# A change to a kernel

A Trainium2 kernel in raw Bass. Each change is traced through the code before it is run; then its result is given, and at the end why.

## The inputs

From the reference program:

~~~python
kernel_name = 'mk_hybrid_d1_jaxref_r8_485be2'
~~~

The reference program's inputs, by name, type and shape:

~~~text
L0_attn_a_x: float32 [16, 256, 128]
L0_attn_a_w_qkv: float32 [128, 384]
L0_attn_a_w_out: float32 [128, 128]
L0_attn_a_head_scales: float32 [8]
L0_attn_b_Wq: float32 [128, 128]
L0_attn_b_Wk: float32 [128, 128]
L0_attn_b_Wv: float32 [128, 128]
L0_ffn_Wr: float32 [8, 128]
L0_ffn_br: float32 [8]
L0_ffn_W1: float32 [8, 512, 128]
L0_ffn_b1: float32 [8, 512]
L0_ffn_W2: float32 [8, 128, 512]
L0_ffn_b2: float32 [8, 128]
L0_ffn_gamma: float32 [128]
L0_ffn_beta: float32 [128]
~~~

## The kernel

This version passes the check below. Parts that the changes do not touch are left out, as marked.

~~~python
from contextlib import ExitStack
import numpy as np
import concourse.bass as bass
from concourse import mybir
F32 = mybir.dt.float32
BF16 = mybir.dt.bfloat16
I32 = mybir.dt.int32
U32 = mybir.dt.uint32
ACT = mybir.ActivationFunctionType
ALU = mybir.AluOpType
AX = mybir.AxisListType
P = 128
B = 16
T = 256
QC = T // P
NT = B * QC
F = 512
FC = F // P
E = 8
TILE = 256
NJ = (2 * B * T + E * (TILE - 1)) // TILE
SLOTS = 3
WCOLS = F + FC * P + FC + P
EPS = 1e-5
MASKED = -1.0e30
PIPE = 8
RING = 3
REGION = B * T + TILE
SPARE = NJ - 2 * B * T // TILE
ROW = P + 2
PAIRS = 2 * B * T
COMBINE, NORM, PROJECT, STACK, MAXIMA, EXPS, LAST = range(7)
OUTPUT, ROUTE, SEND = (7, 6), (8, 7), 8
STAGES = 9
FIRST = 3
STAGES_OF = (PIPE, PIPE + 1)
assert NJ % SLOTS == 0
BANK = [dict(mxT=0, oT=1, lnT=0, tT=0, qk=1, lg=0, v=0, onT=0, pr=0, rank=0),
        dict(mxT=0, lnT=0, v=0, qk=1, tT=0, lg=0, oT=0, oT2=1, rank=1)]
LAYERS = [
    dict(H=8, hd=16, causal=True, products=6, ones=96, groups=2,
         stack=[(0, 0, 2, 1, 2), (1, 0, 1, 1, 2), (1, 1, 1, 1, 2), (0, 0, 2, 2, 1), (1, 2, 1, 1, 1),
                (1, 0, 1, 1, 1)]),
# ... lines 44 to 50 left out
    def __init__(self, i, a, c):
        self.i, self.a, self.c = i, a, c
    def __add__(self, n):
        return At(self.i, self.a, self.c + n)
    def __sub__(self, n):
        return At(self.i, self.a, self.c - n)
    def __mul__(self, n):
        return At(self.i, self.a * n, self.c * n)
    def __floordiv__(self, n):
        assert self.a % n == 0
        return At(self.i, self.a // n, self.c // n)
    __radd__, __rmul__ = __add__, __mul__
class Waiting:
    def __init__(self, engine, semaphore):
        self.engine, self.semaphore = engine, semaphore
    def wait_ge(self, name, n, apart=False):
        if isinstance(n, At):
            assert n.c >= 1, (name, n.a, n.c)
            n = val(n)
            if apart:
                n = self.engine.to_reg(n)
                self.engine.wait_ge(self.semaphore("consts_made"), 1)
            self.engine.wait_ge(self.semaphore(name), n)
        elif n > 0:
            self.engine.wait_ge(self.semaphore(name), n)
def val(n):
    if not isinstance(n, At):
        return n
    return n.i * n.a + n.c if n.c else n.i * n.a
def ds(n, size):
    return bass.ds(val(n), size)
def score_banks(layer, g):
    heads = [4 * g + j for j in range(4)]
    if layer["causal"]:
        return [("wide", heads[0:2]), ("wide", heads[2:4]), ("narrow", heads)]
    return [(c, heads[2 * i:2 * i + 2]) for c in range(QC) for i in range(2)]
def build(nc, x_in, w_a, w_o, wq_t, w_b, hs_in, wr, br, wall, gamma, beta, consts, counts, id_in, pads, out):
    with ExitStack() as ctx:
        def sb(name, shape, dt=F32):
            return ctx.enter_context(nc.sbuf_tensor(name, shape, dt))
        def pb(name):
            return ctx.enter_context(nc.psum_tensor(name, [P, 512], F32))
        scr = [nc.dram_tensor(f"scr{i}", (2, 3, P, T), BF16).ap() for i in range(RING)]
        xs = nc.dram_tensor("xs", (E * REGION + SPARE * TILE, ROW), F32).ap()
        ys = nc.dram_tensor("ys", (PAIRS + (E + SPARE) * TILE, P), F32).ap()
        x = sb("x", [P, NT, P])
        t = sb("t", [P, NT, P])
        cst = sb("cst", [P, 5, P])
        cnt = sb("cnt", [P, 2 * E + NJ])
        identb = sb("identb", [P, P], BF16)
        halfm = sb("halfm", [P, 2, QC])
        minusb = sb("minusb", [P, P], BF16)
        maskm_w = sb("maskm_w", [P, 2, 2, P], BF16)
        maskm_n = sb("maskm_n", [P, 4, P], BF16)
        maske_w = sb("maske_w", [P, 2, 2, P], BF16)
        maske_n = sb("maske_n", [P, 4, P], BF16)
        earlier = sb("earlier", [P, P], BF16)
        onesb = sb("onesb", [P, P], BF16)
# ... lines 109 to 116 left out
        gam = sb("gam", [P, QC, P])
        bet = sb("bet", [P, QC, P])
# ... lines 119 to 127 left out
        qst = sb("qst", [P, RING, 16, T], BF16)
        kst = sb("kst", [P, RING, 16, T], BF16)
# ... lines 130 to 134 left out
        on = sb("on", [P, RING, QC, P])
# ... lines 136 to 160 left out
        t_exp_i = sb("t_exp_i", [P, NJ], I32)
        t_row_i = sb("t_row_i", [P, NJ], I32)
        pad_row = sb("pad_row", [P, E], I32)
        wsl = sb("wsl", [P, SLOTS, WCOLS])
        xt = sb("xt", [P, SLOTS, QC, ROW])
        idw = sb("idw", [P, SLOTS, QC, 2])
        xT = prob[:, 1, :, :].rearrange("p k (a t) -> p (k a) t", a=2)[:, 0:SLOTS, :]
        hT = prob[:, 0, 0:FC // 2, :].rearrange("p k (a t) -> p (k a) t", a=2)
        ysum = sb("ysum", [P, SLOTS, QC, P])
        yt = sb("yt", [P, SLOTS, QC, P])
        yg = sb("yg", [P, RING, 2, QC, P])
        r = sb("r", [P, RING, QC, P])
        pS = [pb("score0"), pb("score1")]
        pM = [pb("max0"), pb("max1")]
        pO = [pb("attn0"), pb("attn1")]
        pX = [pb("misc0"), pb("misc1")]
        pH = [pS[0], pS[1], pM[0], pM[1]]
        pXT, pY = pO[0], pO[1]
        sems = {}
        def s_(name):
            if name not in sems:
                sems[name] = ctx.enter_context(nc.semaphore(name))
            return sems[name]
        for name in """consts_in x_in proj_in weights_in bf_made consts_made filled wq_ps wq_made ones_set spare_in
            c_sum c_add c_stats1 c_stats c_eps c_rstd c_bias c_norm c_gam c_bet c_x
            n_stats1 n_stats n_eps n_rstd n_bias ln_ready lnT_ps lnT_sb qk_ps part1 less1 part2 less2 part3 v_ps v_sb
            max_ps max_read mxT_ps m_hi m_lo exp_ps exp_done av_done o_sb oT_ps rden_done on_done onT_ps onT_sb
            pr_ps x_ready t_stats1 t_stats t_eps t_rstd t_bias t_ready tT_ps tT_sb lg_ps lg_done mx8_done ix8_done
            ixf_done diff e_done oh_done ohb_done den_done w0_done w1_done rank_ps place_done rank_read pick_done
            placed_done index_done id_done chain tiles_known pads_in xT_ps xT_sb idw_done h_ps h_act h_dve y_ps
            ysum_sb yt_sb out_w""".split():
            s_(name)
        for name in "y_in scr_w st_in m_in t_cp scat w_in xt_in y_out".split():
            for i in range(RING):
                s_(f"{name}{i}")
        block = ctx.enter_context(nc.Block())
        def steps(eng, stages, step):
            for s in range(stages):
                step(s, s, [k for k in range(stages) if 0 <= s - k < B])
            with eng.engine.Fori(0, (B - stages) // RING) as i:
                for u in range(RING):
                    step(At(i, RING, stages + u), stages + u, list(range(stages)))
            for s in range(after_loop(stages), B + stages - 1):
                step(s, s, [k for k in range(stages) if 0 <= s - k < B])
        def after_loop(stages):
            return B - (B - stages) % RING
        def attention_steps(eng, li, step):
            early = 1 - li
            steps(eng, STAGES_OF[li], lambda s, m, on_: step(s + early, m + early, [k + early for k in on_]))
        def nth(b, slot, li):
            return (b - slot) // RING + 1 + li * len(range(slot, B, RING))
        def sent(b, slot, li):
            return nth(b, slot, li) * 64
        def tok(b):
            return ds(b * QC, QC)
        def tile_of(a, b, c):
            return a[:, ds(b * QC + c, 1), :].rearrange("p a d -> p (a d)")
        CN, LN, TN = 0, 1, 2
        def dve_stats(src, which, slot):
            for c in range(QC):
                ins = nc.vector.bn_stats(stats[:, which, c, :], src(c))
            return ins
        def dve_mean_var(which, slot):
            for c in range(QC):
                ins = nc.vector.bn_aggr(mv[:, which, slot, c, :], stats[:, which, c, :])
            return ins
        def dve_eps(dve, which, pre, v, slot):
            dve.wait_ge(pre + "_stats", v)
            nc.vector.tensor_scalar(rstd[:, which, slot, :, 0], mv[:, which, slot, :, 1], EPS, None, ALU.add)\
                .then_inc(s_(pre + "_eps"), 1)
        def pool_rstd(pool, which, pre, v, slot):
            pool.wait_ge(pre + "_eps", v)
            half = halfm[:, which, :] if isinstance(which, slice) else halfm[:, 0, :]
            nc.gpsimd.tensor_tensor(rstd[:, which, slot, :, 1], rstd[:, which, slot, :, 0], half, ALU.pow)\
                .then_inc(s_(pre + "_rstd"), 1)
        def dve_bias(dve, which, pre, v, slot):
            dve.wait_ge(pre + "_rstd", v)
            nc.vector.scalar_tensor_tensor(out=rstd[:, which, slot, :, 0], in0=mv[:, which, slot, :, 0], scalar=-1.0,
                                           in1=rstd[:, which, slot, :, 1], op0=ALU.mult, op1=ALU.mult)\
                .then_inc(s_(pre + "_bias"), 1)
        def act_normalise(act, src, dst, which, pre, v, slot):
            act.wait_ge(pre + "_bias", v)
            for c in range(QC):
                ins = nc.scalar.activation(dst(c), src(c), ACT.Identity, bias=rstd[:, which, slot, c, 0:1],
                                           scale=rstd[:, which, slot, c, 1:2])
            return ins
        def sp_results(sp, b, slot, li):
            sp.wait_ge("c_add", B * li + b + 1 - RING, apart=True)
            for k in range(2):
                src = ys[ds(b * T + k * B * T, T), :].rearrange("(c p) d -> p c d", p=P)
                nc.sync.dma_start(yg[:, slot, k, :, :], src).then_inc(s_(f"y_in{slot}"), 16)
        def pool_sum(pool, b, slot, li):
            pool.wait_ge(f"y_in{slot}", nth(b, slot, li) * 32)
            nc.gpsimd.tensor_tensor(yg[:, slot, 0, :, :], yg[:, slot, 0, :, :], yg[:, slot, 1, :, :], ALU.add)\
                .then_inc(s_("c_sum"), 1)
        def add_input(eng, ops, b, slot, li):
            v = B * li + b + 1
            eng.wait_ge("c_sum", v)
            eng.wait_ge("c_x", v - RING)
            ops.tensor_tensor(r[:, slot, :, :], yg[:, slot, 0, :, :], t[:, tok(b), :], ALU.add)\
                .then_inc(s_("c_add"), 1)
        def normalise(eng, ops, b, slot):
            eng.wait_ge("n_rstd", B + b + 1, apart=True)
            for c in range(QC):
                ins = ops.tensor_scalar(r[:, slot, c, :], r[:, slot, c, :], mv[:, CN, slot, c, 0:1],
                                        rstd[:, CN, slot, c, 1:2], ALU.subtract, ALU.mult)
            ins.then_inc(s_("c_norm"), 1)
        def early(li, s, on_):
            return li and COMBINE in on_ and MAXIMA not in on_
        def scale(eng, ops, b, slot, li):
            eng.wait_ge("c_norm", B * li + b + 1)
            ops.tensor_tensor(r[:, slot, :, :], r[:, slot, :, :], gam[:, :, :], ALU.mult)\
                .then_inc(s_("c_gam"), 1)
        def shift_and_add(eng, ops, b, slot, li):
            v = B * li + b + 1
            eng.wait_ge("c_gam", v)
            ops.tensor_tensor(r[:, slot, :, :], r[:, slot, :, :], bet[:, :, :], ALU.add).then_inc(s_("c_bet"), 1)
            eng.wait_ge("c_bet", v)
            ops.tensor_tensor(x[:, tok(b), :], x[:, tok(b), :], r[:, slot, :, :], ALU.add).then_inc(s_("c_x"), 1)
        def counts_of(li):
            L0 = LAYERS[0]
            return B * L0["groups"] * L0["banks"] * li, B * L0["groups"] * li, 2 * B * li
        def names(li, s, m):
            b = [s - k for k in range(STAGES)]
            return b, [(m - k) % RING for k in range(STAGES)], [n + (B * li + 1) for n in b]
        def both_norms(li, b, V, on_):
            which = ([CN] if COMBINE in on_ and li else []) + ([LN] if NORM in on_ else [])
            return which and slice(which[0], which[-1] + 1), V[0] if li else V[1]
        def misc(li, name, n, rows=P, at=0):
            return pX[BANK[li][name]][0:rows, at:at + n]
        def act_attention(act, li):
            L = LAYERS[li]
            H, hd, G, NB = L["H"], L["hd"], L["groups"], L["banks"]
            e0, g0, o0 = counts_of(li)
            OUT, RTE = OUTPUT[li], ROUTE[li]
            def step(s, m, on_):
                b, sl, V = names(li, s, m)
                def exp(st, g, k):
                    if st not in on_:
                        return
                    if k == 0:
                        act.wait_ge("av_done", g0 + b[st] * G + g - 1)
                    act.wait_ge("exp_ps", e0 + (b[st] * G + g) * NB + k + 1)
                    nc.scalar.activation(prob[:, g % 2, k, :], pS[(g * NB + k) % 2][:, :], ACT.Exp)\
                        .then_inc(s_("exp_done"), 1)
                def results(st, half):
                    if st not in on_:
                        return
                    n = G // 2
                    act.wait_ge("av_done", g0 + b[st] * G + (half + 1) * n)
                    nc.scalar.copy(oT[:, sl[st], half * n:half * n + n, :],
                                   pO[half][:, 0:n * T].rearrange("p (a t) -> p a t", a=n)).then_inc(s_("o_sb"), 1)
                def part(i):
                    if PROJECT not in on_:
                        return
                    act.wait_ge(("qk_ps", "less1", "less2")[i], V[2])
                    if i == 0:
                        act.wait_ge(f"scr_w{sl[2]}", 16 * nth(b[2], sl[2], li) - 16)
                    nc.scalar.copy(parts[:, sl[2], :, i, :],
                                   misc(li, "qk", 2 * T).rearrange("p (a t) -> p a t", a=2))\
                        .then_inc(s_(f"part{i + 1}"), 1)
                def values():
                    if MAXIMA in on_:
                        act.wait_ge("v_ps", V[4])
                        nc.scalar.copy(vaug[:, sl[4], :, 0:H, 0:hd],
                                       misc(li, "v", T).rearrange("p (c h d) -> p c h d", c=QC, d=hd))\
                            .then_inc(s_("v_sb"), 1)
                def ln_columns():
                    if PROJECT in on_:
                        act.wait_ge("lnT_ps", V[2])
                        act.wait_ge("v_ps", V[2] - RING)
                        nc.scalar.copy(lnT[:, sl[2], :], misc(li, "lnT", T)).then_inc(s_("lnT_sb"), 1)
                def experts_input():
                    if RTE in on_:
                        act.wait_ge("id_done", V[RTE] - 1)
                        act_normalise(act, lambda c: tile_of(x, b[RTE], c), lambda c: row[:, sl[RTE], c, 0, 0:P],
                                      TN, "t", V[RTE], sl[RTE]).then_inc(s_("t_ready"), 1)
                def input_columns():
                    if RTE in on_:
                        act.wait_ge("tT_ps", V[RTE])
                        nc.scalar.copy(tT[:, sl[RTE], :], misc(li, "tT", T)).then_inc(s_("tT_sb"), 1)
                def norm():
                    if NORM in on_:
                        act.wait_ge("lnT_ps", V[1] - RING)
                        act_normalise(act, lambda c: tile_of(x, b[1], c), lambda c: ln[:, sl[1], c, :], LN, "n",
                                      V[1], sl[0]).then_inc(s_("ln_ready"), 1)
                def choice():
                    if RTE in on_:
                        act.wait_ge("diff", V[RTE])
                        nc.scalar.activation(dv[:, sl[RTE], 1, :], dv[:, sl[RTE], 0, :], ACT.Exp)\
                            .then_inc(s_("e_done"), 1)
# ... lines 352 to 401 left out
        def stacked(b, slot, li):
            n = [16 * len(L["stack"]) for L in LAYERS]
            return nth(b, slot, 0) * n[li] + len(range(slot, B, RING)) * li * n[0]
        def stack_source(slot, li, a, first, n, by, copies):
            L = LAYERS[li]
            src = scr[slot][a][first:first + (n - 1) * by + 1:by].rearrange("s (r h) t -> s r (h t)", h=L["H"])
            if copies == 1:
                return src
            return src.rearrange("s r n -> (s r) n").unsqueeze(0).to_broadcast([copies, n * L["hd"], L["H"] * T])
        def sp_attention(sp, li):
            L = LAYERS[li]
            H, hd, G, NB = L["H"], L["hd"], L["groups"], L["banks"]
            e0, g0, _ = counts_of(li)
            OUT, RTE = OUTPUT[li], ROUTE[li]
            def step(s, m, on_):
                b, sl, V = names(li, s, m)
                if COMBINE in on_:
                    sp_results(sp, b[0], sl[0], 0)
                if EXPS in on_:
                    for i, made in enumerate(("m_hi", "m_lo")):
                        sp.wait_ge(made, V[EXPS], apart=True)
                        nc.sync.dma_start(qst[L["rows"] + i:L["rows"] + i + 1, sl[EXPS], 0:H, :],
                                     mparts[0:2 * H, sl[EXPS], i, :]).then_inc(s_(f"m_in{sl[EXPS]}"), 16)
                if STACK in on_:
                    i3 = sl[3]
                    sp.wait_ge(f"scr_w{i3}", 16 * nth(b[3], i3, li), apart=True)
                    sp.wait_ge("exp_ps", e0 + (b[3] - RING + 1) * G * NB, apart=True)
                    if isinstance(s, int) and s < STACK + RING:
                        sp.wait_ge("ones_set", 1 + li)
                    at = [0, 0]
                    for a, first, n, by, copies in L["stack"]:
                        rows = n * copies * hd
                        dst = (qst, kst)[a][at[a]:at[a] + rows, i3, 0:H, :].rearrange("p h t -> p (h t)")
                        nc.sync.dma_start(dst, stack_source(i3, li, a, first, n, by, copies))\
                            .then_inc(s_(f"st_in{i3}"), 16)
                        at[a] += rows
                if RTE in on_:
                    sp.wait_ge("t_ready", V[RTE], apart=True)
                    nc.sync.dma_start(t[:, tok(b[RTE]), :], row[:, sl[RTE], :, 0, 0:P])\
                        .then_inc(s_(f"t_cp{sl[RTE]}"), 16)
                    nc.sync.dma_start(row[:, sl[RTE], :, 1, 0:P], row[:, sl[RTE], :, 0, 0:P])\
                        .then_inc(s_(f"t_cp{sl[RTE]}"), 16)
                if PROJECT in on_:
                    i2 = sl[2]
                    sp.wait_ge("part3", V[2], apart=True)
                    if not isinstance(s, int) or b[2] >= RING:
                        sp.wait_ge(f"st_in{i2}", stacked(b[2] - RING, i2, li), apart=True)
                    nc.sync.dma_start(scr[i2].rearrange("a s p t -> p (a s) t"),
                                 parts[:, i2, :, :, :].rearrange("p a s t -> p (a s) t"))\
                        .then_inc(s_(f"scr_w{i2}"), 16)
            attention_steps(sp, li, step)
        def pe_attention(pe, li):
            L = LAYERS[li]
            H, hd, G, NB, R = L["H"], L["hd"], L["groups"], L["banks"], L["rows"]
            e0, g0, o0 = counts_of(li)
            OUT, RTE = OUTPUT[li], ROUTE[li]
            def mask(dst, m):
                nc.tensor.matmul(dst, identb[:, :], m, start=True, stop=False, skip_group_check=True)
            def step(s, m, on_):
                b, sl, V = names(li, s, m)
                def count(k, back=0):
                    n = b[k] - back + (B * li + 1)
                    return min(n, B * (li + 1)) if isinstance(n, int) else n
# ... lines 465 to 507 left out
                def banks(g, k):
                    max_bank(g, k)
                    if g == 0:
                        exp_bank(LAST, G - 1, k)
                    else:
                        exp_bank(EXPS, g - 1, k)
# ... lines 514 to 536 left out
                def transposes(name, src):
                    for c in range(QC):
                        tr = nc.tensor.transpose(misc(li, name, P, at=c * P), src(c), ident)
                    return tr
                def ln_columns():
                    pe.wait_ge("m_lo", count(EXPS))
                    if PROJECT in on_:
                        pe.wait_ge("ln_ready", V[2])
                        transposes("lnT", lambda c: ln[:, sl[2], c, :]).then_inc(s_("lnT_ps"), 1)
                def input_columns():
                    if li:
                        pe.wait_ge("v_sb", count(4))
                    else:
                        pe.wait_ge("lnT_sb", count(2))
                    if RTE in on_:
                        pe.wait_ge("t_ready", V[RTE])
                        transposes("tT", lambda c: row[:, sl[RTE], c, 0, 0:P]).then_inc(s_("tT_ps"), 1)
# ... lines 554 to 565 left out
                def less(i):
                    if PROJECT in on_:
                        pe.wait_ge(f"part{i}", V[2])
                        nc.tensor.matmul(misc(li, "qk", 2 * T), minusb[:, :], parts[:, sl[2], :, i - 1, :],
                                         start=False, stop=True, skip_group_check=True).then_inc(s_(f"less{i}"), 1)
# ... lines 571 to 581 left out
                def logits():
                    pe.wait_ge("tT_sb", count(RTE))
                    if RTE in on_:
                        pe.wait_ge("tT_sb", V[RTE])
                        for c in range(QC):
                            mm = nc.tensor.matmul(misc(li, "lg", E, at=c * E), tT[:, sl[RTE], c * P:(c + 1) * P],
                                                  wrs[:, :], start=True, stop=True)
                        mm.then_inc(s_("lg_ps"), 1)
# ... lines 590 to 606 left out
                def maxima_rows():
                    if li:
                        pe.wait_ge("on_done", 2 * count(OUT, 1) - (B + 1))
                    else:
                        pe.wait_ge("rank_read", count(RTE, 1))
                    if EXPS in on_:
                        pe.wait_ge("max_read", e0 + (b[EXPS] + 1) * G * NB)
                        nc.tensor.transpose(misc(li, "mxT", P, rows=2 * H), mx[:, sl[EXPS], 0:2 * H], ident)\
                            .then_inc(s_("mxT_ps"), 1)
# ... lines 616 to 704 left out
        def dve_attention(dve, li):
            L = LAYERS[li]
            H, hd, G, NB = L["H"], L["hd"], L["groups"], L["banks"]
            e0, _, _ = counts_of(li)
            OUT, RTE = OUTPUT[li], ROUTE[li]
            TNS = (OUT, RTE)[li]
# ... lines 711 to 941 left out
        def pool_attention(pool, li):
            OUT, RTE = OUTPUT[li], ROUTE[li]
            def step(s, m, on_):
                b, sl, V = names(li, s, m)
                def send():
                    if SEND not in on_:
                        return
                    slot = sl[SEND]
                    if li == 0 and isinstance(s, int):
                        pool.wait_ge("weights_in", 16 * 6)
                    pool.wait_ge("index_done", V[SEND])
                    if not isinstance(s, int) or b[SEND]:
                        pool.wait_ge(f"scat{(slot - 1) % RING}", sent(b[SEND] - 1, (slot - 1) % RING, li))
                    pool.wait_ge(f"t_cp{slot}", nth(b[SEND], slot, li) * 32)
                    nc.gpsimd.tensor_copy(row[:, slot, :, :, P].bitcast(I32), ids[:, tok(b[SEND]), :])\
                        .then_inc(s_("id_done"), 1)
                    pool.wait_ge("id_done", V[SEND], apart=True)
                    for c in range(QC):
                        for k in range(2):
                            nc.gpsimd.indirect_dma_start(
                                out=xs, out_offset=bass.IndirectOffsetOnAxis(ap=index[:, slot, c, k:k + 1], axis=0),
                                in_=row[:, slot, c, k, :], in_offset=None).then_inc(s_(f"scat{slot}"), 16)
                which, v = both_norms(li, b, V, on_)
                slot = sl[0]
                if COMBINE in on_ and li:
                    pool_sum(pool, b[0], slot, 0)
                    if not early(li, s, on_):
                        add_input(pool, nc.gpsimd, b[0], slot, 0)
                if li:
                    if RTE in on_:
                        pool_rstd(pool, TN, "t", V[RTE], sl[RTE])
                    send()
                if which:
                    pool_rstd(pool, which, "n", v, slot)
                if COMBINE in on_ and li and not early(li, s, on_):
                    normalise(pool, nc.gpsimd, b[0], slot)
                    scale(pool, nc.gpsimd, b[0], slot, 0)
                    shift_and_add(pool, nc.gpsimd, b[0], slot, 0)
                if not li:
                    if OUT in on_:
                        pool_rstd(pool, TN, "t", V[OUT], sl[OUT])
                    send()
            attention_steps(pool, li, step)
        chained = [0]
        def link(dve, ins):
            chained[0] += 1
            ins.then_inc(s_("chain"), 1)
            dve.wait_ge("chain", chained[0])
        def dve_tiles(dve, li):
            dve.wait_ge("rank_read", B * (li + 1))
            if li:
                for k in range(SLOTS):
                    dve.wait_ge(f"w_in{k}", 16 * (NJ // SLOTS))
            nc.vector.tensor_copy(pad_row[:, :], run[:, :])
            link(dve, nc.vector.tensor_tensor(ct[:, :], run[:, :], first_row, ALU.subtract))
            link(dve, nc.vector.tensor_scalar(ct_i[:, :], ct[:, :], float(TILE - 1), None, ALU.add))
            link(dve, nc.vector.tensor_scalar(ct_s[:, :], ct_i[:, :], TILE.bit_length() - 1, None,
                                              ALU.logical_shift_right))
            link(dve, nc.vector.tensor_copy(tiles[:, :], ct_s[:, :]))
            nc.vector.tensor_scalar(skip[:, :], tiles[:, :], -float(TILE), float(REGION), ALU.mult, ALU.add)
            u, d, k = tiles, 1, 0
            while d < E:
                dst = upto[k % 2]
                nc.vector.tensor_copy(dst[:, 0:d], u[:, 0:d])
                link(dve, nc.vector.tensor_tensor(dst[:, d:E], u[:, d:E], u[:, 0:E - d], ALU.add))
                u, d, k = dst, 2 * d, k + 1
            link(dve, nc.vector.tensor_tensor(past[:, :, :], iotaj.unsqueeze(2).to_broadcast([P, NJ, E]),
                                              u[:, :].unsqueeze(1).to_broadcast([P, NJ, E]), ALU.is_ge))
            nc.vector.tensor_reduce(t_exp[:, :], past[:, :, :], axis=AX.X, op=ALU.add)
            link(dve, nc.vector.tensor_tensor(skipped[:, :, :], past[:, :, :],
                                              skip[:, :].unsqueeze(1).to_broadcast([P, NJ, E]), ALU.mult))
            link(dve, nc.vector.tensor_reduce(t_row[:, :], skipped[:, :, :], axis=AX.X, op=ALU.add))
            nc.vector.tensor_scalar(t_exp_i[:, :], t_exp[:, :], float(E - 1), None, ALU.min)
            nc.vector.scalar_tensor_tensor(out=t_row_i[:, :], in0=iotaj, scalar=float(TILE), in1=t_row[:, :],
                                           op0=ALU.mult, op1=ALU.add).then_inc(s_("tiles_known"), 1)
            link(dve, nc.vector.tensor_copy(run[:, :], first_row))
        def tile_loop(eng, body):
            first = SLOTS + 1
            turns = (NJ - first - 1) // SLOTS
            for j in range(first):
                body(j, j % SLOTS)
            with eng.engine.Fori(0, turns) as i:
                for k in range(first, first + SLOTS):
                    body(At(i, SLOTS, k), k % SLOTS)
            for j in range(first + turns * SLOTS, NJ):
                body(j, j % SLOTS)
        def turn(li, j, k):
            return (j - k) // SLOTS + 1 + NJ // SLOTS * li
        def before(j, n):
            return isinstance(j, int) and j < n
        def pad(ops, experts):
            for e in experts:
                at = ops.value_load(pad_row[0:1, e:e + 1], min_val=0, max_val=E * REGION - TILE)
                ops.dma_start(xs[bass.ds(at, TILE), :], pads[e * TILE:(e + 1) * TILE, :])\
                    .then_inc(s_("pads_in"), 16)
        def sp_experts(sp, li):
            sp.wait_ge("tiles_known", li + 1)
            pad(nc.sync, range(E // 2, E))
            sp.wait_ge("pads_in", 16 * E * (li + 1))
            sp.wait_ge("spare_in", 16)
            for k in range(RING):
                sp.wait_ge(f"scat{k}", sent(B - 1 - (B - 1 - k) % RING, k, li))
            def body(j, k):
                n = nc.sync.snap(val(j)) if isinstance(j, At) else j
                sp.wait_ge("idw_done", NJ * li + j + 1 - SLOTS, apart=True)
                sp.wait_ge("xT_ps", NJ * li + j + 1 - SLOTS, apart=True)
                at = nc.sync.value_load(t_row_i[0:1, bass.ds(n, 1)], min_val=0,
                                        max_val=E * REGION + (SPARE - 1) * TILE)
                nc.sync.dma_start(xt[:, k, :, :], xs[bass.ds(at, TILE), :].rearrange("(c p) d -> p c d", p=P))\
                    .then_inc(s_(f"xt_in{k}"), 16)
                e = nc.sync.value_load(t_exp_i[0:1, bass.ds(n, 1)], min_val=0, max_val=E - 1)
                sp.wait_ge("ysum_sb", NJ * li + j + 1 - SLOTS, apart=True)
                nc.sync.dma_start(wsl[:, k, :], wall[bass.ds(e, 1), :, :].rearrange("a p c -> p (a c)"))\
                    .then_inc(s_(f"w_in{k}"), 16)
            tile_loop(sp, body)
        def pe_experts(pe, li):
# ... lines 1058 to 1060 left out
            def rows_in(j, k):
                pe.wait_ge(f"xt_in{k}", turn(li, j, k) * 16)
                pe.wait_ge("xT_sb", n0 + j)
                for c in range(QC):
                    tr = nc.tensor.transpose(pXT[:, c * P:(c + 1) * P], xt[:, k, c, 0:P], ident)
                tr.then_inc(s_("xT_ps"), 1)
            def body(j, k):
# ... lines 1068 to 1074 left out
                if not isinstance(j, int) or j + 1 < NJ:
                    rows_in(j + 1, (k + 1) % SLOTS)
                pe.wait_ge("ysum_sb", n0 + j)
                for f in range(FC):
                    pe.wait_ge("h_dve" if f % 2 else "h_act", (n0 + j) * 2 + f // 2 + 1)
# ... lines 1080 to 1086 left out
        def bias1(k, f):
            return wsl[:, k, F + FC * P + f:F + FC * P + f + 1]
        def act_experts(act, li):
            n0 = NJ * li
            act.wait_ge("tiles_known", li + 1)
            pad(nc.scalar, range(E // 2))
            def body(j, k):
                for f in (0, 2):
                    act.wait_ge("h_ps", (n0 + j) * FC + f + 1)
                    act.wait_ge("y_ps", n0 + j)
                    nc.scalar.activation(hT[:, f, :], pH[f][:, 0:TILE], ACT.Relu, bias=bias1(k, f))\
                        .then_inc(s_("h_act"), 1)
                    if f == 0 and not before(j, 1):
                        weighed(j - 1, (k - 1) % SLOTS)
            def weighed(j, k):
                act.wait_ge("ysum_sb", n0 + j + 1)
                for c in range(QC):
                    ins = nc.scalar.activation(yt[:, k, c, :], ysum[:, k, c, :], ACT.Identity,
                                               scale=idw[:, k, c, 1:2])
                ins.then_inc(s_("yt_sb"), 1)
            tile_loop(act, body)
            weighed(NJ - 1, (NJ - 1) % SLOTS)
        def dve_experts(dve, li):
            n0 = NJ * li
            def columns(j, k):
                dve.wait_ge("xT_ps", n0 + j + 1)
                nc.vector.tensor_copy(xT[:, k, :], pXT[:, 0:TILE]).then_inc(s_("xT_sb"), 1)
            def results(j, k):
                dve.wait_ge(f"y_out{k}", turn(li, j, k) * 32 - 32)
                nc.vector.tensor_copy(idw[:, k, :, :].bitcast(I32), xt[:, k, :, P:P + 2].bitcast(I32))\
                    .then_inc(s_("idw_done"), 1)
                dve.wait_ge("y_ps", n0 + j + 1)
                nc.vector.tensor_tensor(ysum[:, k, :, :], pY[:, 0:TILE].rearrange("p (c d) -> p c d", c=QC),
                                        wsl[:, k, WCOLS - P:WCOLS].unsqueeze(1).to_broadcast([P, QC, P]), ALU.add)\
                    .then_inc(s_("ysum_sb"), 1)
            def body(j, k):
                if not before(j, 1):
                    results(j - 1, (k - 1) % SLOTS)
                for f in (1, 3):
                    dve.wait_ge("h_ps", (n0 + j) * FC + f + 1)
                    dve.wait_ge("y_ps", n0 + j)
                    nc.vector.tensor_scalar(hT[:, f, :], pH[f][:, 0:TILE], bias1(k, f), 0.0, ALU.add, ALU.max)\
                        .then_inc(s_("h_dve"), 1)
                if not isinstance(j, int) or j + 1 < NJ:
                    columns(j + 1, (k + 1) % SLOTS)
            columns(0, 0)
            tile_loop(dve, body)
            results(NJ - 1, (NJ - 1) % SLOTS)
        def pool_experts(pool, li):
            if not li:
                pool.wait_ge("av_done", B * LAYERS[0]["groups"])
                pool_fill(pool, LAYERS[1])
            def body(j, k):
                pool.wait_ge("yt_sb", NJ * li + j + 1, apart=True)
                for c in range(QC):
                    nc.gpsimd.indirect_dma_start(
                        out=ys, out_offset=bass.IndirectOffsetOnAxis(ap=idw[:, k, c, 0:1].bitcast(U32), axis=0),
                        in_=yt[:, k, c, :], in_offset=None).then_inc(s_(f"y_out{k}"), 16)
            tile_loop(pool, body)
        def pool_fill(pool, L):
            pair_of_ones = float(np.array([0x3F803F80], np.uint32).view(np.float32)[0])
            n = 2 * LAYERS.index(L)
            nc.gpsimd.memset(kst[L["ones"]:L["ones"] + 32, :, :, :].bitcast(F32), pair_of_ones)\
                .then_inc(s_("filled"), 1)
            pool.wait_ge("filled", n + 1)
            nc.gpsimd.memset(vaug[:, :, :, :, :], 0.0).then_inc(s_("filled"), 1)
            pool.wait_ge("filled", n + 2)
            nc.gpsimd.memset(vaug[:, :, :, :, L["hd"]:L["hd"] + 1], 1.0).then_inc(s_("ones_set"), 1)
        @block.sync
        def _(sp):
            sp = Waiting(sp, s_)
            nc.sync.dma_start(cst[:, :, :], consts.rearrange("s p c -> p s c")).then_inc(s_("consts_in"), 16)
            nc.sync.dma_start(cnt[:, 0:2 * E + NJ], counts).then_inc(s_("consts_in"), 16)
            nc.sync.dma_start(hs[:, :], hs_in).then_inc(s_("consts_in"), 16)
            nc.sync.dma_start(wqt[:, :], wq_t).then_inc(s_("consts_in"), 16)
            for lo, hi in ((0, FIRST), (FIRST, B)):
                nc.sync.dma_start(x[:, lo * QC:hi * QC, :],
                                  x_in[lo:hi].rearrange("b (c p) d -> p (b c) d", p=P)).then_inc(s_("x_in"), 16)
                if lo == 0:
                    nc.sync.dma_start(wqkv[0][:, 1:3, :], w_a.rearrange("p (a c) -> p a c", a=2))\
                        .then_inc(s_("proj_in"), 16)
                    nc.sync.dma_start(wqkv[1][:, :, :], w_b.rearrange("p (a c) -> p a c", a=3))\
                        .then_inc(s_("proj_in"), 16)
            nc.sync.dma_start(wo[:, :], w_o).then_inc(s_("weights_in"), 16)
            nc.sync.dma_start(wrs[:, :], wr).then_inc(s_("weights_in"), 16)
            nc.sync.dma_start(brs[:, :, :], br.unsqueeze(1).to_broadcast([P, QC, E])).then_inc(s_("weights_in"), 16)
            nc.sync.dma_start(gam[:, :, :], gamma.unsqueeze(1).to_broadcast([P, QC, P])).then_inc(s_("weights_in"), 16)
            nc.sync.dma_start(bet[:, :, :], beta.unsqueeze(1).to_broadcast([P, QC, P])).then_inc(s_("weights_in"), 16)
            nc.sync.dma_start(ids[:, :, :], id_in.rearrange("p (n k) -> p n k", k=2)).then_inc(s_("weights_in"), 16)
            nc.sync.dma_start(xs[E * REGION:E * REGION + SPARE * TILE, :], pads[E * TILE:(E + SPARE) * TILE, :])\
                .then_inc(s_("spare_in"), 16)
            for li in range(2):
                sp_attention(sp, li)
                sp_experts(sp, li)
                for k in range(SLOTS):
                    sp.wait_ge(f"y_out{k}", 32 * (NJ // SLOTS) * (li + 1))
            def step(s, m, on_):
                if 0 in on_:
                    sp_results(sp, s, m % RING, 1)
            steps(sp, 3, step)
            sp.wait_ge("out_w", 16 * B)
        @block.vector
        def _(dve):
            dve = Waiting(dve, s_)
            nc.vector.memset(onesb[:, :], 1.0)
            nc.vector.memset(halfm[:, :, :], -0.5)
            for mk in (maskm_w, maske_w):
                nc.vector.memset(mk[:, :, :, :], 0.0).then_inc(s_("bf_made"), 1)
            dve.wait_ge("bf_made", 2)
            dve.wait_ge("consts_in", 64)
            link(dve, nc.vector.tensor_scalar(geo[:, :], cst[:, 4, :], hs[:, 0:1], None, ALU.mult))
            link(dve, nc.vector.scalar_tensor_tensor(out=geo[:, :], in0=cst[:, 0, :],
                                                     scalar=float(LAYERS[0]["hd"]) ** -0.5, in1=geo[:, :],
                                                     op0=ALU.mult, op1=ALU.add))
            nc.vector.tensor_copy(identb[:, :], cst[:, 0, :])
            nc.vector.tensor_scalar(minusb[:, :], cst[:, 0, :], -1.0, None, ALU.mult)
            nc.vector.tensor_copy(earlier[:, :], cst[:, 3, :])
            nc.vector.tensor_copy(run[:, :], first_row)
            for a in range(2):
                nc.vector.tensor_copy(maskm_w[:, a, 1, :], cst[:, 1, :])
                nc.vector.tensor_copy(maske_w[:, a, 0, :], cst[:, 2, :])
            for a in range(4):
                nc.vector.tensor_copy(maskm_n[:, a, :], cst[:, 1, :])
                ins = nc.vector.tensor_copy(maske_n[:, a, :], cst[:, 2, :])
            ins.then_inc(s_("consts_made"), 1)
            dve.wait_ge("proj_in", 16 * 2)
            dve.wait_ge("wq_ps", 1)
            nc.vector.tensor_copy(wqkv[0][:, 0, :], pX[0][:, 0:P])
            nc.vector.tensor_scalar(wqkv[1][:, 0, :], wqkv[1][:, 0, :], float(LAYERS[1]["hd"]) ** -0.5, None,
                                    ALU.mult).then_inc(s_("wq_made"), 1)
            for li in range(2):
                dve_attention(dve, li)
                dve_tiles(dve, li)
                dve_experts(dve, li)
            def step(s, m, on_):
                if 0 in on_:
                    slot, v = m % RING, s + 1
                    add_input(dve, nc.vector, s, slot, 1)
                    dve.wait_ge("c_add", v + B, apart=True)
                    dve_stats(lambda c: r[:, slot, c, :], CN, slot).then_inc(s_("c_stats1"), 1)
                if 1 in on_:
                    dve_bias(dve, CN, "c", s, (m - 1) % RING)
                if 0 in on_:
                    dve.wait_ge("c_stats1", v, apart=True)
                    dve_mean_var(CN, slot).then_inc(s_("c_stats"), 1)
                    dve_eps(dve, CN, "c", v, slot)
                if 2 in on_:
                    shift_and_add(dve, nc.vector, s - 2, (m - 2) % RING, 1)
            steps(dve, 3, step)
        @block.tensor
        def _(pe):
            pe = Waiting(pe, s_)
            pe.wait_ge("consts_made", 1)
            nc.tensor.matmul(pX[0][:, 0:P], wqt[:, :], geo[:, :], start=True, stop=True).then_inc(s_("wq_ps"), 1)
            pe.wait_ge("wq_made", 1)
            for li in range(2):
                if li:
                    pe.wait_ge("ysum_sb", NJ)
                    pe.wait_ge("ones_set", 2)
                else:
                    pe.wait_ge("ones_set", 1)
                pe_attention(pe, li)
                pe_experts(pe, li)
        @block.scalar
        def _(act):
            act = Waiting(act, s_)
            act.wait_ge("ones_set", 1)
            for li in range(2):
                if li:
                    act.wait_ge("ones_set", 2)
                act_attention(act, li)
                act_experts(act, li)
            def step(s, m, on_):
                if 1 in on_:
                    slot = (m - 1) % RING
                    act_normalise(act, lambda c: r[:, slot, c, :], lambda c: r[:, slot, c, :], CN, "c",
                                  s, slot).then_inc(s_("c_norm"), 1)
                if 2 in on_:
                    b = s - 2
                    act.wait_ge("c_x", b + B + 1, apart=True)
                    nc.scalar.dma_start(out[ds(b, 1), :, :].rearrange("a (c p) d -> p (a c) d", p=P),
                                        x[:, tok(b), :]).then_inc(s_("out_w"), 16)
            steps(act, 3, step)
        @block.gpsimd
        def _(pool):
            pool = Waiting(pool, s_)
            pool_fill(pool, LAYERS[0])
            pool.wait_ge("consts_made", 1)
            for li in range(2):
                pool_attention(pool, li)
                pool_experts(pool, li)
            def step(s, m, on_):
                if 0 in on_:
                    pool_sum(pool, s, m % RING, 1)
                if 1 in on_:
                    pool_rstd(pool, CN, "c", s, (m - 1) % RING)
                if 2 in on_:
                    scale(pool, nc.gpsimd, s - 2, (m - 2) % RING, 1)
            steps(pool, 3, step)
def kernel(**inputs):
    import numpy as _np
    import concourse.bacc as _bacc
    from concourse import mybir as _mybir
    from concourse.bass_utils import run_bass_kernel_spmd as _run
    a = {k: _np.ascontiguousarray(v) for k, v in inputs.items()}
    D = P
    def by_row(w, H):
        return w.reshape(D, H, D // H).transpose(0, 2, 1).reshape(D, D)
    HA, HB = LAYERS[0]["H"], LAYERS[1]["H"]
    wqkv = a["L0_attn_a_w_qkv"]
    dirs = _np.array([[(i >> 2 & 1) * 2 - 1, (i >> 1 & 1) * 2 - 1, (i & 1) * 2 - 1] for i in range(HA)],
# ... lines 1298 to 1320 left out
    arrays = {
# ... lines 1322 to 1327 left out
        "hs_in": _np.tile(a["L0_attn_a_head_scales"], D // HA).reshape(D, 1),
# ... lines 1329 to 1337 left out
    for name, array in arrays.items():
        array = _np.ascontiguousarray(array)
        given["in_" + name] = array
        aps[name] = nc.dram_tensor("in_" + name, array.shape, _mybir.dt.from_np(array.dtype),
                                   kind="ExternalInput").ap()
    out = nc.dram_tensor("out_x", (B, T, D), F32, kind="ExternalOutput").ap()
# ... lines 1344 to 1347 left out
~~~

## The check

Each version is built for the chip and then run in the instruction-level simulator with its race detector on. The run must end, and the outputs must be finite and agree with the reference within bounds. A version can fail by a data race, a semaphore race, a deadlock, NaN or inf, wrong values, a read of memory that it has not written, or a refusal by the build. The simulator fills memory that was never written with NaN and refuses most reads of bytes that still belong to an earlier tile.

## Change 1, to the kernel above

~~~diff
--- before.py
+++ after.py
@@ -28,6 +28,9 @@
 REGION = B * T + TILE
 SPARE = NJ - 2 * B * T // TILE
 ROW = P + 2
+LC = 4
+LAST_CHUNKS = NT // LC
+LAST_SLOTS = 6
 PAIRS = 2 * B * T
 COMBINE, NORM, PROJECT, STACK, MAXIMA, EXPS, LAST = range(7)
 OUTPUT, ROUTE, SEND = (7, 6), (8, 7), 8
@@ -93,7 +96,7 @@
         scr = [nc.dram_tensor(f"scr{i}", (2, 3, P, T), BF16).ap() for i in range(RING)]
         xs = nc.dram_tensor("xs", (E * REGION + SPARE * TILE, ROW), F32).ap()
         ys = nc.dram_tensor("ys", (PAIRS + (E + SPARE) * TILE, P), F32).ap()
-        x = sb("x", [P, NT, P])
+        x = sb("x", [P, NT + 1, P])
         t = sb("t", [P, NT, P])
         cst = sb("cst", [P, 5, P])
         cnt = sb("cnt", [P, 2 * E + NJ])
@@ -170,6 +173,13 @@
         yt = sb("yt", [P, SLOTS, QC, P])
         yg = sb("yg", [P, RING, 2, QC, P])
         r = sb("r", [P, RING, QC, P])
+        l_stat = sb("l_stat", [P, LAST_CHUNKS, LC, 6])
+        l_mv = sb("l_mv", [P, LAST_CHUNKS, LC, 2])
+        l_rs = sb("l_rs", [P, LAST_CHUNKS, LC, 2])
+        yl = qst[:, :, :, :].rearrange("p s h t -> p (s h t)").bitcast(F32)\
+            .rearrange("p (g k c d) -> p g k c d", g=LAST_SLOTS, k=2, c=LC)
+        rl = kst[:, :, :, :].rearrange("p s h t -> p (s h t)").bitcast(F32)\
+            .rearrange("p (g c d) -> p g c d", c=LC, d=P)
         pS = [pb("score0"), pb("score1")]
         pM = [pb("max0"), pb("max1")]
         pO = [pb("attn0"), pb("attn1")]
@@ -188,11 +198,13 @@
             pr_ps x_ready t_stats1 t_stats t_eps t_rstd t_bias t_ready tT_ps tT_sb lg_ps lg_done mx8_done ix8_done
             ixf_done diff e_done oh_done ohb_done den_done w0_done w1_done rank_ps place_done rank_read pick_done
             placed_done index_done id_done chain tiles_known pads_in xT_ps xT_sb idw_done h_ps h_act h_dve y_ps
-            ysum_sb yt_sb out_w""".split():
+            ysum_sb yt_sb out_w x_bet l_sum l_add l_stats1 l_stats l_eps l_rstd l_bias l_norm l_gam l_x""".split():
             s_(name)
         for name in "y_in scr_w st_in m_in t_cp scat w_in xt_in y_out".split():
             for i in range(RING):
                 s_(f"{name}{i}")
+        for i in range(LAST_SLOTS):
+            s_(f"l_in{i}")
         block = ctx.enter_context(nc.Block())
         def steps(eng, stages, step):
             for s in range(stages):
@@ -1142,6 +1154,11 @@
                     nc.gpsimd.indirect_dma_start(
                         out=ys, out_offset=bass.IndirectOffsetOnAxis(ap=idw[:, k, c, 0:1].bitcast(U32), axis=0),
                         in_=yt[:, k, c, :], in_offset=None).then_inc(s_(f"y_out{k}"), 16)
+                if li and SLOTS + 1 <= (j.c if isinstance(j, At) else j) < SLOTS + 1 + NT:
+                    at = ds(j - (SLOTS + 1), 1)
+                    nc.gpsimd.tensor_tensor(x[:, at, :], x[:, at, :], bet[:, 0:1, :], ALU.add).then_inc(s_("x_bet"), 1)
+            if li:
+                pool.wait_ge("t_ready", 2 * B)
             tile_loop(pool, body)
         def pool_fill(pool, L):
             pair_of_ones = float(np.array([0x3F803F80], np.uint32).view(np.float32)[0])
@@ -1180,16 +1197,30 @@
                 sp_experts(sp, li)
                 for k in range(SLOTS):
                     sp.wait_ge(f"y_out{k}", 32 * (NJ // SLOTS) * (li + 1))
-            def step(s, m, on_):
-                if 0 in on_:
-                    sp_results(sp, s, m % RING, 1)
-            steps(sp, 3, step)
-            sp.wait_ge("out_w", 16 * B)
+            def load(g):
+                if g >= LAST_SLOTS:
+                    sp.wait_ge("l_add", g - LAST_SLOTS + 1)
+                for k in range(2):
+                    at = k * B * T + g * LC * P
+                    nc.sync.dma_start(yl[:, g % LAST_SLOTS, k, :, :],
+                                      ys[at:at + LC * P, :].rearrange("(c p) d -> p c d", p=P))\
+                        .then_inc(s_(f"l_in{g % LAST_SLOTS}"), 16)
+            def store(g):
+                n = LC // QC
+                sp.wait_ge("l_x", g + 1)
+                nc.sync.dma_start(out[g * n:(g + 1) * n].rearrange("b (c p) d -> p (b c) d", p=P),
+                                  x[:, g * LC:(g + 1) * LC, :]).then_inc(s_("out_w"), 16)
+            for g in range(LAST_CHUNKS):
+                load(g)
+            for g in range(LAST_CHUNKS):
+                store(g)
+            sp.wait_ge("out_w", 16 * LAST_CHUNKS)
         @block.vector
         def _(dve):
             dve = Waiting(dve, s_)
             nc.vector.memset(onesb[:, :], 1.0)
             nc.vector.memset(halfm[:, :, :], -0.5)
+            nc.vector.memset(x[:, NT:NT + 1, :], 0.0)
             for mk in (maskm_w, maske_w):
                 nc.vector.memset(mk[:, :, :, :], 0.0).then_inc(s_("bf_made"), 1)
             dve.wait_ge("bf_made", 2)
@@ -1218,21 +1249,54 @@
                 dve_attention(dve, li)
                 dve_tiles(dve, li)
                 dve_experts(dve, li)
-            def step(s, m, on_):
-                if 0 in on_:
-                    slot, v = m % RING, s + 1
-                    add_input(dve, nc.vector, s, slot, 1)
-                    dve.wait_ge("c_add", v + B, apart=True)
-                    dve_stats(lambda c: r[:, slot, c, :], CN, slot).then_inc(s_("c_stats1"), 1)
-                if 1 in on_:
-                    dve_bias(dve, CN, "c", s, (m - 1) % RING)
-                if 0 in on_:
-                    dve.wait_ge("c_stats1", v, apart=True)
-                    dve_mean_var(CN, slot).then_inc(s_("c_stats"), 1)
-                    dve_eps(dve, CN, "c", v, slot)
-                if 2 in on_:
-                    shift_and_add(dve, nc.vector, s - 2, (m - 2) % RING, 1)
-            steps(dve, 3, step)
+            def sums(g):
+                dve.wait_ge("l_sum", g + 1)
+                nc.vector.tensor_tensor(rl[:, g, :, :], yl[:, g % LAST_SLOTS, 0, :, :], t[:, g * LC:(g + 1) * LC, :],
+                                        ALU.add).then_inc(s_("l_add"), 1)
+            def moments(g):
+                dve.wait_ge("l_add", g + 1)
+                for c in range(LC):
+                    ins = nc.vector.bn_stats(l_stat[:, g, c, :], rl[:, g, c, :])
+                ins.then_inc(s_("l_stats1"), 1)
+            def mean_var(g):
+                dve.wait_ge("l_stats1", g + 1)
+                for c in range(LC):
+                    ins = nc.vector.bn_aggr(l_mv[:, g, c, :], l_stat[:, g, c, :])
+                ins.then_inc(s_("l_stats"), 1)
+            def spread(g):
+                dve.wait_ge("l_stats", g + 1)
+                nc.vector.tensor_scalar(l_rs[:, g, :, 0], l_mv[:, g, :, 1], EPS, None, ALU.add)\
+                    .then_inc(s_("l_eps"), 1)
+            def bias(g):
+                dve.wait_ge("l_rstd", g + 1)
+                nc.vector.scalar_tensor_tensor(out=l_rs[:, g, :, 0], in0=l_mv[:, g, :, 0], scalar=-1.0,
+                                               in1=l_rs[:, g, :, 1], op0=ALU.mult, op1=ALU.mult)\
+                    .then_inc(s_("l_bias"), 1)
+            def gained(g):
+                dve.wait_ge("l_norm", g + 1)
+                nc.vector.tensor_tensor(rl[:, g, :, :], rl[:, g, :, :],
+                                        gam[:, 0:1, :].to_broadcast([P, LC, P]), ALU.mult).then_inc(s_("l_gam"), 1)
+            def added(g):
+                dve.wait_ge("x_bet", NT)
+                dve.wait_ge("l_gam", g + 1)
+                nc.vector.tensor_tensor(x[:, g * LC:(g + 1) * LC, :], x[:, g * LC:(g + 1) * LC, :], rl[:, g, :, :],
+                                        ALU.add).then_inc(s_("l_x"), 1)
+            for s in range(LAST_CHUNKS + 2):
+                new, old = s < LAST_CHUNKS, s >= 2
+                if new:
+                    sums(s)
+                if 1 <= s <= LAST_CHUNKS:
+                    bias(s - 1)
+                if new:
+                    moments(s)
+                if old:
+                    gained(s - 2)
+                if new:
+                    mean_var(s)
+                if old:
+                    added(s - 2)
+                if new:
+                    spread(s)
         @block.tensor
         def _(pe):
             pe = Waiting(pe, s_)
@@ -1256,17 +1320,12 @@
                     act.wait_ge("ones_set", 2)
                 act_attention(act, li)
                 act_experts(act, li)
-            def step(s, m, on_):
-                if 1 in on_:
-                    slot = (m - 1) % RING
-                    act_normalise(act, lambda c: r[:, slot, c, :], lambda c: r[:, slot, c, :], CN, "c",
-                                  s, slot).then_inc(s_("c_norm"), 1)
-                if 2 in on_:
-                    b = s - 2
-                    act.wait_ge("c_x", b + B + 1, apart=True)
-                    nc.scalar.dma_start(out[ds(b, 1), :, :].rearrange("a (c p) d -> p (a c) d", p=P),
-                                        x[:, tok(b), :]).then_inc(s_("out_w"), 16)
-            steps(act, 3, step)
+            for g in range(LAST_CHUNKS):
+                act.wait_ge("l_bias", g + 1)
+                for c in range(LC):
+                    ins = nc.scalar.activation(rl[:, g, c, :], rl[:, g, c, :], ACT.Identity, bias=l_rs[:, g, c, 0:1],
+                                               scale=l_rs[:, g, c, 1:2])
+                ins.then_inc(s_("l_norm"), 1)
         @block.gpsimd
         def _(pool):
             pool = Waiting(pool, s_)
@@ -1275,14 +1334,21 @@
             for li in range(2):
                 pool_attention(pool, li)
                 pool_experts(pool, li)
-            def step(s, m, on_):
-                if 0 in on_:
-                    pool_sum(pool, s, m % RING, 1)
-                if 1 in on_:
-                    pool_rstd(pool, CN, "c", s, (m - 1) % RING)
-                if 2 in on_:
-                    scale(pool, nc.gpsimd, s - 2, (m - 2) % RING, 1)
-            steps(pool, 3, step)
+            def sums(g):
+                slot = g % LAST_SLOTS
+                pool.wait_ge(f"l_in{slot}", 32 * (g // LAST_SLOTS + 1))
+                nc.gpsimd.tensor_tensor(yl[:, slot, 0, :, :], yl[:, slot, 0, :, :], yl[:, slot, 1, :, :], ALU.add)\
+                    .then_inc(s_("l_sum"), 1)
+            def inverse(g):
+                pool.wait_ge("l_eps", g + 1)
+                nc.gpsimd.tensor_tensor(l_rs[:, g, :, 1], l_rs[:, g, :, 0],
+                                        halfm[:, :, :].rearrange("p a c -> p (a c)"), ALU.pow)\
+                    .then_inc(s_("l_rstd"), 1)
+            for s in range(LAST_CHUNKS + 1):
+                if s < LAST_CHUNKS:
+                    sums(s)
+                if s:
+                    inverse(s - 1)
 def kernel(**inputs):
     import numpy as _np
     import concourse.bacc as _bacc
~~~

### Trace

1. Hunks in order.
   - Constants `LC = 4`, `LAST_CHUNKS = NT // LC`, `LAST_SLOTS = 6`.
   - `x` grows to `[P, NT + 1, P]`.
   - New SBUF `l_stat`, `l_mv`, `l_rs`; views `yl` over `qst` and `rl` over `kst`.
   - Semaphores: `x_bet`, ten `l_*` names and `l_in0..5`.
   - `pool_experts`: a wait on `t_ready`, and per-tile `x += bet` with `x_bet`.
   - SP tail: `load`/`store`, a new `out_w` total.
   - DVE: memset of `x[:, NT:NT + 1, :]`; tail rewritten over eight chunks.
   - ACT tail: in-place normalise of `rl`; the output DMA leaves this queue.
   - Pool tail: `sums` and `inverse`.

2. Sizes. B=16 and QC=2 give NT=32, so LAST_CHUNKS=8. NJ = (8192+2040)//256 = 39. Per partition, `qst` holds 3·16·256 = 12288 bf16, or 6144 F32 words; `yl` is 6·2·4·128 = 6144, so d=128 exactly. `kst` gives 6144/512 = 12 groups for `rl`, of which g=0..7 are used. New SBUF is 512+768+256+256 = 1792 bytes per partition. Part of the allocation is left out, so the total cannot be formed; the growth is small. Semaphores: 94 named plus 27 in rings is 121, and 17 more make 138, under the 256 on the core, of which some are reserved.

3. Does the dynamic row index leave `x`? `tile_loop` has first=4 and turns=(39-4-1)//3=11. Integer j=0..3 fail `SLOTS + 1 <=`. In the loop `j.c` is 4, 5 or 6, always inside 4..35, so the add is emitted in all three bodies. Rows are j-4: first trip 0, 1, 2; i=5 gives 15, 16, 17; i=10 gives 30, 31, 32. Tail j=37, 38 fail `< 36`. Thus 33 adds run, rows 0..32, one each. Row 32 is the added row, and `nc.vector.memset(x[:, NT:NT + 1, :], 0.0)` writes it first. That memset precedes `consts_made` on DVE, and Pool waits for `consts_made` before anything after its fill. `At - 4` has c=0, which `val` handles with `n.i * n.a`. In bounds and written.

4. Who else touches `x` while Pool adds `bet`? Printed readers in layer 1 are `norm` and `experts_input`, both on ACT; the statistics and the projection add (partly left out) feed `x_ready` and `t_bias`. `t_ready` is incremented once per b per layer, total 32. `pool.wait_ge("t_ready", 2 * B)` therefore needs the last `experts_input`, itself behind `t_bias` on DVE for the last b. `norm` runs earlier on the in-order ACT queue. No expert body names `x`. The wait cannot hang Pool, because layer 1's final `send` already waits for `index_done`, downstream of `t_ready`. Ordered.

5. Is `bet` loaded for Pool? `pool.wait_ge("weights_in", 16 * 6)` runs in layer 0's first sends, and exactly six DMAs increment it. `gam`, now read by DVE in `gained`, is covered transitively: that Pool wait precedes `l_sum`, which DVE waits on. `bet[:, 0:1, :]` is [P,1,P], matching `x[:, at, :]`.

6. Can the wait of 32 on `x_bet` pass for a wrong set of rows? One engine increments it, one row per instruction. The Trainium skill describes the GpSimd queue as strict FIFO. Moreover, `l_sum` comes from Pool's tail, after all 33 adds. `added` writes rows 0..31 only.

7. Are `qst` and `kst` free when the tail writes them? SP first waits `y_out{k}` ≥ 32·13·2 = 832 for each k, the full two-layer count (13 tiles per slot per layer, two DMAs of 16 each). A `y_out` follows Pool's `yt_sb`, ACT's `ysum_sb`, DVE's `y_ps`, and PE's expert work, which sits behind all PE attention work. PE is the consumer of both buffers, and `exp_bank`/`max_bank` are partly left out, so their own waits on staged DMAs are not judged here. `pool_fill` for layer 1 ran during layer 0's experts. `rl` is written by DVE only after `l_sum`, downstream of the same `y_out`. `prob`, which carries xT and hT, is separate storage.

8. Loads. g=0: rows 0..511 and 4096..4607; g=7: 3584..4095 and 7680..8191, all below PAIRS=8192. Each slot gets two DMAs, 32 per use; Pool waits 32, and for g=6, 7 waits 64. The Trainium skill says the data has landed only once the full increment arrives, and warns about two DMAs in flight sharing a semaphore. Can the second use satisfy the first wait? `load(6)` waits `l_add` ≥ 1, which follows Pool's `l_sum` for g=0, which follows the wait for 32. So no. The slot itself is also released: Pool has read both halves and DVE has read half 0 by then. `load(7)` uses `l_add` ≥ 2.

9. Is `t` ready for DVE in `sums`? Layer 1's `send` on Pool waits `t_cp` ≥ nth·32 for each b, counting both copies; `l_sum` follows on Pool. Rows g·4..g·4+3 cover 0..31 and match token order p, b·2+c, the same as ys rows (c p) starting at g·512.

10. The chain per chunk: `sums` → `l_add` → `moments` → `l_stats1` → `mean_var` → `l_stats` → `spread` → `l_eps` → `inverse` → `l_rstd` → `bias` → `l_bias` → ACT → `l_norm` → `gained` → `l_gam` → `added` → `l_x` → store. Each same-engine DVE read-after-write has its wait, which matters because the Trainium skill warns that DVE's drain does not make such a read safe. In `bias`, column 0 of `l_rs` is overwritten after Pool read it, closed by `l_rstd`. ACT reads column 1, written by Pool; its `l_bias` follows DVE's `l_rstd`.

11. Do the interleavings lock? DVE s=0 issues sums, moments, mean_var, spread of chunk 0. Pool s=1 does sums(1), then inverse(0) on `l_eps` 1, already due. DVE s=1: sums(1), bias(0), moments(1). s=2: gained(0) needs `l_norm` 1, which ACT gives from `l_bias` 1. s=6: sums(6) needs load 6, which needs only `l_add` 1. s=8: bias(7) (Pool's last trip gives inverse(7)), gained(6), added(6); s=9: chunk 7. SP finishes loading without any store dependency. Stores raise `out_w` to 16·8=128, the awaited figure. Nothing cycles.

12. Operands. `halfm` flattened is 2·2=4 columns, equal to LC, against `l_rs[:, g, :, 1]` of [P,4]; it was memset to -0.5. `gam[:, 0:1, :]` broadcast to four rows is legal by its size-1 dim. All tail operands are SBUF F32 starting at partition 0, so GpSimd touches no PSUM and DVE's two inputs share a start quadrant. `out[g*2:g*2+2]` merges b and c since T=2·P, as `x_in` does.

13. Values. r = y0+y1+t; the scale is rstd, the bias -mean·rstd; the result is x + bet + gam·norm. The old tail added bet to gam·norm first, so only rounding differs. The removed `c_*`, `y_in` and ACT `out_w` increments lose their waits with them; layer 1's combine still uses v up to 16 and `y_in` with li=0 counts.

14. Forecast: a pass. The riskiest new access is Pool's early `x += bet` under the expert loop; `pool.wait_ge("t_ready", 2 * B)` closes it before and `dve.wait_ge("x_bet", NT)` after, with row 32 absorbing the surplus add. The residual doubt lies in the unseen allocation total and the partly hidden attention code.

Verdict before the run: it passes the check (chance of passing: 91 in 100).

### Result

The version passed the check. It also gave the right result on a Trainium2 chip.

## Why change 1 passed

A near version failed with a data race:

~~~text
RaceCondition: Serialization hazard (Pool instruction with Q7 core 6 writing SBUF partitions 96-111 then Pool instruction with Q7 core 0 writing SBUF partitions 96-111): the earlier instruction is Pool instruction #5 and engine Pool is only synchronized with Pool instructions through #4 when the current instruction issues; two Q7 cores both reading, or both writing, the same 16 SBUF partitions at the same time can corrupt data and hang the Pool engine (seen on trn2 hardware). Make the Pool engine wait for the earlier instruction's completion before it issues the current one.
Earlier instruction:
I-12065 :  PL Memset out=[dt.float32@x_set+4096:[[4224, 128], [1, 128]]] mode=Const constant=0 
[cut]
~~~

From that version to this one:

~~~diff
--- before.py
+++ after.py
@@ -1221,4 +1221,5 @@
             nc.vector.memset(onesb[:, :], 1.0)
             nc.vector.memset(halfm[:, :, :], -0.5)
+            nc.vector.memset(x[:, NT:NT + 1, :], 0.0)
             for mk in (maskm_w, maske_w):
                 nc.vector.memset(mk[:, :, :, :], 0.0).then_inc(s_("bf_made"), 1)
@@ -1329,5 +1330,4 @@
         def _(pool):
             pool = Waiting(pool, s_)
-            nc.gpsimd.memset(x[:, NT:NT + 1, :], 0.0)
             pool_fill(pool, LAYERS[0])
             pool.wait_ge("consts_made", 1)
~~~

The surplus row is the easiest place to break. The expert loop emits 33 adds of `bet[:, 0:1, :]` to rows 0 to 32, so row 32 of `x` must be written first.

This version writes it on DVE: `nc.vector.memset(x[:, NT:NT + 1, :], 0.0)`. It stands before the DVE instruction that raises `consts_made`, and Pool runs `pool.wait_ge("consts_made", 1)` before its first add.

The near version had the same memset on Pool, directly ahead of `pool_fill(pool, LAYERS[0])`, with no wait between. The printed destination, `x_set+4096:[[4224, 128], [1, 128]]`, is row 32 over 128 partitions: 32·128 = 4096 and 33·128 = 4224. From start 0, core 6 writes partitions 96-111. The later instruction is cut from the message. It is likely the first fill, `kst[L["ones"]:L["ones"] + 32, ...]` with `ones=96`: its cores count from partition 96, so core 0 writes 96-111.

The rule comes from the message: two cores must not write the same 16 partitions with the earlier instruction unfinished. The GPSIMD page agrees that consecutive Pool instructions are no barrier between cores. With the memset on DVE, that Pool pair is gone. Inside `pool_fill` the `filled` waits separate the fills.

Before and after the adds, `pool.wait_ge("t_ready", 2 * B)` and `dve.wait_ge("x_bet", NT)` keep order.

The trace in hindsight. The forecast was right. Step 3 decided it: 11 trips of three bodies, 33 adds, row 32 written by the DVE memset ahead of `consts_made`. It did not ask how a Pool memset there would meet the fill at partition 96, which the near version's run shows to be the sharp edge.

Step 4 is false in "Printed readers in layer 1 are `norm` and `experts_input`, both on ACT": `shift_and_add(pool, ...)` on Pool also reads and writes `x` in layer 1.

Step 3's "`At - 4` has c=0" holds for the first body alone; the others have c=1 and 2.

Steps 4 and 7 rested partly on left-out attention code. The pass settles the unformed space total and, for the simulator run, those orderings; the chip run gave right values.

To carry over. When an initialising write is added for a padding row, check its neighbours on the same engine: on Pool, a full-partition write followed without a wait by one starting at another partition puts two Q7 cores on the same 16 partitions.
